# A change to a kernel

A Trainium2 kernel in Tile. Each change is traced through the code before it is run; then its result is given, and at the end why.

## The inputs

The reference program's inputs, by name, type and shape:

~~~text
L0_attn_a_x: float32 [2, 2048, 512]
L0_attn_a_W_rvk: float32 [1536, 512]
L0_attn_a_W_out: float32 [512, 512]
L0_attn_a_time_decay: float32 [512]
L0_attn_a_time_first: float32 [512]
L0_attn_b_in_proj_w: float32 [2048, 512]
L0_attn_b_conv_w: float32 [1024, 1, 4]
L0_attn_b_conv_b: float32 [1024]
L0_attn_b_x_proj_w: float32 [160, 1024]
L0_attn_b_dt_proj_w: float32 [1024, 128]
L0_attn_b_dt_proj_b: float32 [1024]
L0_attn_b_A_log: float32 [1024, 16]
L0_attn_b_D_param: float32 [1024]
L0_attn_b_out_proj_w: float32 [512, 1024]
L0_ffn_lut: float32 [16]
L0_ffn_gate_idx: int32 [1376, 512]
L0_ffn_up_idx: int32 [1376, 512]
L0_ffn_down_idx: int32 [512, 1376]
~~~

## The kernel

This version passes the check below.

~~~python
from contextlib import ExitStack
import concourse.bass as bass
import concourse.tile as tile
from concourse import mybir
from concourse.masks import make_identity
from concourse._compat import with_exitstack
F32 = mybir.dt.float32
I32 = mybir.dt.int32
AF = mybir.ActivationFunctionType
ALU = mybir.AluOpType
PSUM = bass.MemoryType.PSUM
DRAM = bass.MemoryType.DRAM
P = 128
NTOK = 4096
SEQ = 2048
C = 512
KC = C // P
FF = 1376
NF = (FF + P - 1) // P
NLUT = 16
DI = 1024
ND = DI // P
NS = 16
RK = 128
KCONV = 4
EPS = 1e-5
TA = 512
TB = 256
SLOTS = 32
NQ = NS // 4
def rows(i):
    return min(P, FF - i * P)
class Line:
    def __init__(self):
        self.items = []
    def at(self, t, fn, *args):
        self.items.append((t, len(self.items), fn, args))
    def emit(self):
        for _, _, fn, args in sorted(self.items, key=lambda item: item[:2]):
            fn(*args)
@with_exitstack
def block_kernel(ctx: ExitStack, tc: tile.TileContext, a: dict, out: bass.AP):
    nc = tc.nc
    V, S, G, PE = nc.vector, nc.scalar, nc.gpsimd, nc.tensor
    const = ctx.enter_context(tc.tile_pool(name="const", bufs=1))
    dram = ctx.enter_context(tc.tile_pool(name="dram", bufs=1, space=DRAM))
    ident = const.tile([P, P], F32, name="ident")
    make_identity(nc, ident)
    mhalf = const.tile([P, 4], F32, name="mhalf")
    G.memset(mhalf, -0.5)
    lut = const.tile([P, NLUT], F32, name="lut")
    nc.sync.dma_start(lut, a["lut"].partition_broadcast(P))
    wff = [dram.tile([P, 3 * C], F32, name=f"wff{i}") for i in range(NF)]
    x1d = [dram.tile([TA, C], F32, name=f"x1d{i}") for i in range(NTOK // TA)]
    def layernorm_T(xt, n, xnT, small, new_xn, trp):
        st = small.tile([P, n, 6], F32, tag="st", name="st")
        mv = small.tile([P, n, 2], F32, tag="mv", name="mv")
        rs = small.tile([P, n, 1], F32, tag="rs", name="rs")
        for j in range(n):
            V.bn_stats(st[:, j, :], xt(j))
            V.bn_aggr(mv[:, j, :], st[:, j, :])
        G.tensor_scalar(rs, mv[:, :, 1:2], EPS, None, ALU.add)
        G.tensor_tensor(rs[:, :, 0], rs[:, :, 0], mhalf[:, :n], ALU.pow)
        for j in range(n):
            xn = new_xn()
            V.tensor_scalar(xn, xt(j), mv[:, j, 0:1], rs[:, j, :], ALU.subtract, ALU.mult)
            tr = trp.tile([P, KC, P], F32, tag="mm", name="tr")
            for k in range(KC):
                PE.transpose(tr[:, k, :], xn[:, k * P : (k + 1) * P], ident)
            S.copy(xnT[:, :, j * P : (j + 1) * P], tr)
    with ExitStack() as pa:
        wpool = pa.enter_context(tc.tile_pool(name="a_w", bufs=1))
        xp = pa.enter_context(tc.tile_pool(name="a_x", bufs=2))
        xnp = pa.enter_context(tc.tile_pool(name="a_xn", bufs=2))
        small = pa.enter_context(tc.tile_pool(name="a_small", bufs=2))
        carp = pa.enter_context(tc.tile_pool(name="a_car", bufs=2))
        wk = pa.enter_context(tc.tile_pool(name="a_wk", bufs=11))
        lp = pa.enter_context(tc.tile_pool(name="a_lut", bufs=1))
        mmp = pa.enter_context(tc.tile_pool(name="a_mm", bufs=5, space=PSUM))
        lkp = pa.enter_context(tc.tile_pool(name="a_lk", bufs=3, space=PSUM))
        wcol = wpool.tile([P, KC], F32, name="wcol")
        ucol = wpool.tile([P, KC], F32, name="ucol")
        nc.sync.dma_start(wcol, a["time_decay"])
        nc.sync.dma_start(ucol, a["time_first"])
        S.activation(wcol, wcol, AF.Exp)
        V.tensor_scalar(wcol, wcol, -1.0, None, ALU.mult)
        wu = wpool.tile([P, KC], F32, name="wu")
        nwu = wpool.tile([P, KC], F32, name="nwu")
        V.tensor_tensor(wu, wcol, ucol, ALU.add)
        V.tensor_scalar(nwu, wu, -1.0, None, ALU.mult)
        wrvk = wpool.tile([P, KC, 3 * C], F32, name="wrvk")
        wout = wpool.tile([P, KC, C], F32, name="wout")
        def load_x(i):
            xt = xp.tile([P, TA // P, C], F32, tag="x", name="x")
            nc.sync.dma_start(
                xt, a["x"][i * TA : (i + 1) * TA, :].rearrange("(j p) c -> p j c", p=P)
            )
            return xt
        first = load_x(0)
        for k in range(KC):
            nc.sync.dma_start(wrvk[:, k, :], a["w_rvk"][k * P : (k + 1) * P, :])
        nc.sync.dma_start(wout, a["w_out"].rearrange("(k p) d -> p k d", p=P))
        poly = wpool.tile([P, NLUT], I32, name="poly")
        V.tensor_copy(poly, lut.bitcast(I32))
        for k in range(4):
            half = poly.rearrange("p (a t b) -> p a t b", t=2, b=1 << k)
            V.tensor_tensor(half[:, :, 1, :], half[:, :, 1, :], half[:, :, 0, :], ALU.bitwise_xor)
        def lookup(i):
            def it(name, bufs=1):
                return lp.tile([P, 3 * C], I32, tag=name, name=name, bufs=bufs)
            ix = it("ix", 2)
            nc.sync.dma_start(ix, a["idx"][i])
            m = [it(f"m{k}") for k in range(4)]
            for k in range(4):
                V.tensor_scalar(m[k], ix, 31 - k, 31, ALU.logical_shift_left,
                                ALU.arith_shift_right)
            m01 = it("m01")
            V.tensor_tensor(m01, m[0], m[1], ALU.bitwise_and)
            def low(to, hi):
                c = [poly[:, 4 * hi + i : 4 * hi + i + 1] for i in range(4)]
                V.tensor_scalar(to, m[0], c[1], c[0], ALU.bitwise_and, ALU.bitwise_xor)
                V.scalar_tensor_tensor(to, m[1], c[2], to, ALU.bitwise_and, ALU.bitwise_xor)
                V.scalar_tensor_tensor(to, m01, c[3], to, ALU.bitwise_and, ALU.bitwise_xor)
            g, t = it("g"), it("t", 2)
            low(t, 3)
            V.tensor_tensor(t, t, m[2], ALU.bitwise_and)
            low(g, 2)
            V.tensor_tensor(t, t, g, ALU.bitwise_xor)
            V.tensor_tensor(t, t, m[3], ALU.bitwise_and)
            low(g, 1)
            V.tensor_tensor(g, g, m[2], ALU.bitwise_and)
            V.tensor_tensor(t, t, g, ALU.bitwise_xor)
            low(g, 0)
            V.tensor_tensor(t, t, g, ALU.bitwise_xor)
            nc.sync.dma_start(wff[i], t.bitcast(F32))
        BF16 = mybir.dt.bfloat16
        rest = wpool.tile([P, NLUT], F32, name="rest")
        wide = wpool.tile([P, NLUT], F32, name="wide")
        V.tensor_copy(rest, lut)
        pieces = wpool.tile([P, 3, NLUT, P], BF16, name="pieces")
        for q in range(3):
            piece = wpool.tile([P, NLUT], BF16, name=f"piece{q}")
            V.tensor_copy(piece, rest)
            V.tensor_copy(wide, piece)
            V.tensor_tensor(rest, rest, wide, ALU.subtract)
            for j in range(NLUT):
                S.activation(pieces[:, q, j, :], ident, AF.Copy, scale=wide[:, j : j + 1])
        def lookup_pe(i):
            ix = lp.tile([P, 3 * C], I32, tag="ix", name="ix", bufs=2)
            nc.sync.dma_start(ix, a["idx"][i])
            ixb = lp.tile([P, 3 * C], BF16, tag="ixb", name="ixb", bufs=1)
            S.copy(ixb, ix)
            w = [lkp.tile([P, C], F32, tag="lk", name="lk") for _ in range(3)]
            for j in range(NLUT):
                one = lp.tile([P, 3 * C], BF16, tag="one", name="one", bufs=3)
                V.tensor_scalar(one, ixb, float(j), None, ALU.is_equal)
                for q in range(3):
                    for b in range(3):
                        PE.matmul(w[b], lhsT=pieces[:, q, j, :], rhs=one[:, b * C : (b + 1) * C],
                                  start=(j == 0 and q == 0), stop=(j == NLUT - 1 and q == 2))
            t = lp.tile([P, 3 * C], I32, tag="t", name="t", bufs=2)
            for b in range(3):
                S.copy(t.bitcast(F32)[:, b * C : (b + 1) * C], w[b])
            nc.sync.dma_start(wff[i], t.bitcast(F32))
        nchunk = NTOK // TA
        car = None
        for ci in range(nchunk):
            xt = first if ci == 0 else load_x(ci)
            xnT = xp.tile([P, KC, TA], F32, tag="xnT", name="xnT")
            layernorm_T(lambda j: xt[:, j, :], TA // P, xnT, small,
                        lambda: xnp.tile([P, C], F32, tag="xn", name="xn"), mmp)
            yT = xp.tile([P, KC, TA], F32, tag="yT", name="yT", bufs=1)
            for c in range(KC):
                def proj(which):
                    ps = mmp.tile([P, TA], F32, tag="mm", name="ps")
                    lo = which * C + c * P
                    for k in range(KC):
                        PE.matmul(ps, lhsT=wrvk[:, k, lo : lo + P], rhs=xnT[:, k, :],
                                  start=(k == 0), stop=(k == KC - 1))
                    return ps
                def t(name):
                    return wk.tile([P, TA], F32, tag="wk", name=name)
                k_ps, r_ps, v_ps = proj(2), proj(0), proj(1)
                w1 = wcol[:, c : c + 1]
                er = t("er")
                S.activation(er, r_ps, AF.Exp, scale=-1.0)
                st3 = wk.tile([P, 3, TA + 1], F32, tag="opq", name="opq", bufs=2)
                o, pp, qq = (st3[:, d, :] for d in range(3))
                if ci % (SEQ // TA) == 0:
                    V.memset(o[:, 0:1], -1e38)
                    V.memset(pp[:, 0:1], 0.0)
                    V.memset(qq[:, 0:1], 0.0)
                else:
                    S.copy(st3[:, :, 0], car[:, :, c])
                if c == 0:
                    nxt = carp.tile([P, 3, KC], F32, tag="car", name="car")
                old, new = slice(0, TA), slice(1, TA + 1)
                V.tensor_tensor_scan(o[:, new], w1.to_broadcast([P, TA]), k_ps, o[:, 0:1],
                                     ALU.add, ALU.max)
                e = t("e")
                V.scalar_tensor_tensor(e, o[:, old], w1, k_ps, ALU.add, ALU.subtract)
                a2, aa = (mmp.tile([P, TA], F32, tag="mm", name=n) for n in ("a2", "aa"))
                b2, bb, aaS = t("b2"), t("bb"), t("aaS")
                S.activation(b2, e, AF.Relu)
                S.activation(b2, b2, AF.Exp, scale=-1.0)
                S.activation(a2, e, AF.Relu, scale=-1.0)
                S.activation(a2, a2, AF.Exp, scale=-1.0)
                S.activation(bb, e, AF.Relu, bias=nwu[:, c : c + 1])
                S.activation(bb, bb, AF.Exp, scale=-1.0)
                S.activation(aaS, e, AF.Relu, bias=wu[:, c : c + 1], scale=-1.0)
                S.activation(aaS, aaS, AF.Exp, scale=-1.0)
                S.copy(aa, aaS)
                bv, vb = t("bv"), t("vb")
                V.tensor_tensor(bv, b2, v_ps, ALU.mult)
                V.tensor_tensor(vb, bb, v_ps, ALU.mult)
                V.tensor_tensor_scan(pp[:, new], a2, bv, pp[:, 0:1], ALU.mult, ALU.add)
                V.tensor_tensor_scan(qq[:, new], a2, b2, qq[:, 0:1], ALU.mult, ALU.add)
                S.copy(nxt[:, :, c], st3[:, :, TA])
                G.tensor_tensor(aaS, aaS, pp[:, old], ALU.mult)
                G.tensor_tensor(vb, aaS, vb, ALU.add)
                V.tensor_tensor(aa, aa, qq[:, old], ALU.mult)
                V.tensor_tensor(aa, aa, bb, ALU.add)
                V.scalar_tensor_tensor(aa, er, 1.0, aa, ALU.add, ALU.mult)
                V.reciprocal(aa, aa)
                V.tensor_tensor(yT[:, c, :], vb, aa, ALU.mult)
            car = nxt
            for j in range(TA // P):
                po = mmp.tile([P, C], F32, tag="mm", name="po")
                for k in range(KC):
                    PE.matmul(po, lhsT=yT[:, k, j * P : (j + 1) * P], rhs=wout[:, k, :],
                              start=(k == 0), stop=(k == KC - 1))
                V.tensor_tensor(xt[:, j, :], xt[:, j, :], po, ALU.add)
            nc.sync.dma_start(x1d[ci].rearrange("(j p) c -> p j c", p=P), xt)
            for i in range(NF * ci // nchunk, NF * (ci + 1) // nchunk):
                (lookup_pe if i % 2 else lookup)(i)
    with ExitStack() as pb:
        wpool = pb.enter_context(tc.tile_pool(name="b_w", bufs=1))
        xp = pb.enter_context(tc.tile_pool(name="b_x", bufs=8))
        wgup = pb.enter_context(tc.tile_pool(name="b_wgu", bufs=4))
        wsp = pb.enter_context(tc.tile_pool(name="b_ws", bufs=8))
        tp = pb.enter_context(tc.tile_pool(name="b_T", bufs=4))
        hp = pb.enter_context(tc.tile_pool(name="b_h", bufs=13))
        up = pb.enter_context(tc.tile_pool(name="b_u", bufs=2))
        dp = pb.enter_context(tc.tile_pool(name="b_d", bufs=2))
        dbp = pb.enter_context(tc.tile_pool(name="b_db", bufs=6))
        bcp = pb.enter_context(tc.tile_pool(name="b_bc", bufs=2))
        sgp = pb.enter_context(tc.tile_pool(name="b_sg", bufs=3))
        wk = pb.enter_context(tc.tile_pool(name="b_wk", bufs=2))
        small = pb.enter_context(tc.tile_pool(name="b_small", bufs=2))
        bcd_p = pb.enter_context(tc.tile_pool(name="b_bcd", bufs=2, space=DRAM))
        mmp = pb.enter_context(tc.tile_pool(name="b_mm", bufs=3, space=PSUM))
        yp = pb.enter_context(tc.tile_pool(name="b_y", bufs=2, space=PSUM))
        dap = pb.enter_context(tc.tile_pool(name="b_dA", bufs=3, space=PSUM))
        cw = wpool.tile([P, ND, KCONV], F32, name="cw")
        cb = wpool.tile([P, ND], F32, name="cb")
        dtb = wpool.tile([P, ND], F32, name="dtb")
        dcol = wpool.tile([P, ND], F32, name="dcol")
        acol = wpool.tile([P, ND, NS], F32, name="acol")
        for tl, nm in ((cw, "conv_w"), (cb, "conv_b"), (dtb, "dt_b"), (dcol, "D"), (acol, "A_log")):
            nc.sync.dma_start(tl, a[nm])
        S.activation(acol, acol, AF.Exp)
        V.tensor_scalar(acol, acol, -1.0, None, ALU.mult)
        diag = wpool.tile([P, ND, P], F32, name="diag")
        for c in range(ND):
            V.tensor_scalar(diag[:, c, :], ident, dcol[:, c : c + 1], None, ALU.mult)
        hst = wpool.tile([P, ND, NS], F32, name="hst")
        cst = wpool.tile([P, ND, KCONV - 1], F32, name="cst")
        wxp = wpool.tile([P, ND, RK + 2 * NS], F32, name="wxp")
        wdt = wpool.tile([P, DI], F32, name="wdt")
        nc.sync.dma_start(wxp, a["x_proj"].rearrange("(k p) d -> p k d", p=P))
        nc.sync.dma_start(wdt, a["dt_proj"])
        nchunk = NTOK // TB
        NJ = TB // P
        line = Line()
        xs = {}
        def mm(name="ps"):
            return mmp.tile([P, 2, TB], F32, tag="mm", name=name)
        def small_w(src):
            w = wsp.tile([P, C], F32, tag="w", name="w")
            nc.sync.dma_start(w, src)
            return w
        def load_x(ci):
            xs[ci] = []
            for j in range(NJ):
                x1 = xp.tile([P, C], F32, tag="x", name="x")
                r = (ci * TB + j * P) % TA
                nc.sync.dma_start(x1, x1d[(ci * TB + j * P) // TA][r : r + P, :])
                xs[ci].append(x1)
        def store_x(ci):
            for j in range(NJ):
                r = ci * TB + j * P
                nc.sync.dma_start(out[r : r + P, :], xs[ci][j])
            del xs[ci]
        def ln(t, ci, box):
            def stats():
                box["xnT"] = tp.tile([P, KC, TB], F32, tag="xnT", name="xnT")
                st = small.tile([P, NJ, 6], F32, tag="st", name="st")
                mv = small.tile([P, NJ, 2], F32, tag="mv", name="mv")
                rs = small.tile([P, NJ, 1], F32, tag="rs", name="rs")
                for j in range(NJ):
                    V.bn_stats(st[:, j, :], xs[ci][j])
                    V.bn_aggr(mv[:, j, :], st[:, j, :])
                G.tensor_scalar(rs, mv[:, :, 1:2], EPS, None, ALU.add)
                G.tensor_tensor(rs[:, :, 0], rs[:, :, 0], mhalf[:, :NJ], ALU.pow)
                box["mv"], box["rs"] = mv, rs
            def scale(j):
                box["xn", j] = wk.tile([P, C], F32, tag="xn", name="xn")
                V.tensor_scalar(box["xn", j], xs[ci][j], box["mv"][:, j, 0:1], box["rs"][:, j, :],
                                ALU.subtract, ALU.mult)
            def turn(j):
                tr = mmp.tile([P, KC, P], F32, tag="mm", name="tr")
                for k in range(KC):
                    PE.transpose(tr[:, k, :], box["xn", j][:, k * P : (k + 1) * P], ident)
                S.copy(box["xnT"][:, :, j * P : (j + 1) * P], tr)
            line.at(t, stats)
            for j in range(NJ):
                line.at(t + 0.7 + 0.1 * j, scale, j)
                line.at(t + 1.0 + 0.1 * j, turn, j)
        def residual(t, dt, ci, n, lhsT, rhs, loads):
            po = []
            def first():
                for j in range(NJ):
                    po.append(mmp.tile([P, C], F32, tag="mm", name="po"))
            def one(i):
                for j in range(NJ):
                    PE.matmul(po[j], lhsT=lhsT(i)[:, j * P : (j + 1) * P], rhs=rhs(i),
                              start=(i == 0), stop=(i == n - 1))
            def add(j):
                V.tensor_tensor(xs[ci][j], xs[ci][j], po[j], ALU.add)
            line.at(t, first)
            for i in range(n):
                line.at(t + dt * i - 4.0, loads, i)
                line.at(t + dt * i + 0.01, one, i)
            for j in range(NJ):
                line.at(t + dt * n + 0.2, add, j)
        def feed_forward(t, dt, td, dtd, ci):
            box, hT, wgu, wd, ps = {}, {}, {}, {}, {}
            ln(t - 1.8, ci, box)
            def load(i):
                wgu[i] = wgup.tile([P, 2, KC, P], F32, tag="wgu", name="wgu")
                nc.sync.dma_start(wgu[i].rearrange("p a k f -> p (a k f)"), wff[i][:, : 2 * C])
            def product(i):
                m = rows(i)
                ps[i] = mm()
                for j in range(2):
                    for k in range(KC):
                        PE.matmul(ps[i][:m, j, :], lhsT=wgu[i][:, j, k, :m], rhs=box["xnT"][:, k, :],
                                  start=(k == 0), stop=(k == KC - 1))
            def gate(i):
                m = rows(i)
                hT[i] = hp.tile([P, TB], F32, tag="hT", name="hT")
                S.activation(hT[i][:m], ps[i][:m, 0, :], AF.Silu)
                V.tensor_tensor(hT[i][:m], hT[i][:m], ps[i][:m, 1, :], ALU.mult)
            def load_d(i):
                wd[i] = small_w(wff[i][:, 2 * C :])
            for i in range(NF):
                ti = t + dt * i
                line.at(ti - 2.5 * max(1.0, dt), load, i)
                line.at(ti, product, i)
                line.at(t + dt * min(i | 1, NF - 1) + 0.75, gate, i)
            residual(td, dtd, ci, NF, lambda i: hT[i][: rows(i)], lambda i: wd[i][: rows(i)], load_d)
        def front(t, ci, box):
            ln(t - 1.8, ci, box)
            wi, xin, ps = {}, {}, {}
            def load(c):
                wi[c] = small_w(a["in_proj"][c])
            def product(cp):
                ps[cp] = mm()
                for j in range(2):
                    w = wi[2 * cp + j].rearrange("p (k f) -> p k f", k=KC)
                    for k in range(KC):
                        PE.matmul(ps[cp][:, j, :], lhsT=w[:, k, :], rhs=box["xnT"][:, k, :],
                                  start=(k == 0), stop=(k == KC - 1))
            def copy(cp):
                two = slice(2 * cp, 2 * cp + 2)
                x = xin[cp] = wk.tile([P, 2, TB + KCONV - 1], F32, tag="xin", name="xin")
                if ci % (SEQ // TB) == 0:
                    G.memset(x[:, :, : KCONV - 1], 0.0)
                else:
                    S.copy(x[:, :, : KCONV - 1], cst[:, two, :])
                S.copy(x[:, :, KCONV - 1 :], ps[cp])
                S.copy(cst[:, two, :], x[:, :, TB:])
                for j in range(2):
                    c = 2 * cp + j
                    S.activation(ps[cp][:, j, :], ps[cp][:, j, :], AF.Identity,
                                 bias=cb[:, c : c + 1], scale=cw[:, c, KCONV - 1 : KCONV])
            def taps(cp, j):
                c = 2 * cp + j
                for i in range(KCONV - 1):
                    V.scalar_tensor_tensor(ps[cp][:, j, :], xin[cp][:, j, i : i + TB],
                                           cw[:, c, i : i + 1], ps[cp][:, j, :], ALU.mult, ALU.add)
            def unit(cp):
                if cp == 0:
                    box["u"] = up.tile([P, ND, TB], F32, tag="u", name="u")
                S.activation(box["u"][:, 2 * cp : 2 * cp + 2, :], ps[cp], AF.Silu)
            for cp in range(ND // 2):
                tc_ = t + 1.6 * cp
                for j in range(2):
                    line.at(tc_ - 4.0 + 0.5 * j, load, 2 * cp + j)
                line.at(tc_, product, cp)
                line.at(tc_ + 0.7, copy, cp)
                for j in range(2):
                    line.at(tc_ + 1.1 + 0.5 * j, taps, cp, j)
                line.at(t + 1.6 * cp + 2.3, unit, cp)
            def x_product():
                p2 = mm()
                for j, (lo, m) in enumerate(((0, RK), (RK, 2 * NS))):
                    for c in range(ND):
                        PE.matmul(p2[:m, j, :], lhsT=wxp[:, c, lo : lo + m], rhs=box["u"][:, c, :],
                                  start=(c == 0), stop=(c == ND - 1))
                bcs = wk.tile([2 * NS, TB], F32, tag="bcs", name="bcs", bufs=1)
                S.copy(bcs, p2[: 2 * NS, 1, :])
                box["dtl"] = wk.tile([P, TB], F32, tag="dtl", name="dtl")
                S.copy(box["dtl"], p2[:, 0, :])
                box["bcd"] = bcd_p.tile([2 * NS, TB], F32, tag="bcd", name="bcd")
                nc.sync.dma_start(box["bcd"], bcs)
            line.at(t + 7.8, x_product)
            step_size(t + 9.5, box, 0)
            step_size(t + SLOTS / 2 + 9.5, box, 1)
        def step_size(t, box, half):
            ps, w1, lt = {}, {}, {}
            def product(q):
                if q == 0:
                    box["dl", half] = dp.tile([P, 4, TB], F32, tag="dl", name="dl")
                    box["du", half] = dp.tile([P, 4, TB], F32, tag="du", name="du")
                dl = box["dl", half]
                ps[q] = mm()
                for j in range(2):
                    c = 4 * half + 2 * q + j
                    PE.matmul(ps[q][:, j, :], lhsT=wdt[:, c * P : (c + 1) * P], rhs=box["dtl"],
                              start=True, stop=True)
                for j in range(2):
                    c = 4 * half + 2 * q + j
                    S.activation(dl[:, 2 * q + j, :], ps[q][:, j, :], AF.Relu, bias=dtb[:, c : c + 1])
                    S.activation(ps[q][:, j, :], ps[q][:, j, :], AF.Abs, bias=dtb[:, c : c + 1])
            def grow(q):
                S.activation(ps[q], ps[q], AF.Exp, scale=-1.0)
                w1[q] = wk.tile([P, 2, TB], F32, tag="w1", name="w1")
                S.activation(w1[q], ps[q], AF.Identity, bias=1.0)
            def log(q):
                lt[q] = wk.tile([P, 2, TB], F32, tag="lt", name="lt")
                S.activation(lt[q], w1[q], AF.Ln)
                V.scalar_tensor_tensor(w1[q], w1[q], 1.0, ps[q], ALU.subtract, ALU.subtract)
            def close(q):
                two = slice(2 * q, 2 * q + 2)
                dl, du = box["dl", half], box["du", half]
                G.tensor_tensor(dl[:, two, :], dl[:, two, :], lt[q], ALU.add)
                G.tensor_tensor(dl[:, two, :], dl[:, two, :], w1[q], ALU.subtract)
                G.tensor_tensor(du[:, two, :], dl[:, two, :],
                                box["u"][:, 4 * half + 2 * q : 4 * half + 2 * q + 2, :], ALU.mult)
            for q in range(2):
                line.at(t + 0.4 * q, product, q)
                line.at(t + 1.2 + 0.1 * q, grow, q)
                line.at(t + 1.8 + 0.1 * q, log, q)
                line.at(t + 2.6 + 0.6 * q, close, q)
        def scan(t, ci, box):
            y, sg, bs, cs, db, wi = {}, {}, {}, {}, {}, {}
            def load(half, q):
                for w, to in ((0, bs), (1, cs)):
                    b = to[half, q] = bcp.tile([P, 4, TB], F32, tag=f"bc{w}", name=f"bc{w}")
                    r = w * NS + 4 * q
                    nc.sync.dma_start(b, box["bcd"][r : r + 4, :].partition_broadcast(P))
            def load_g(c):
                wi[c] = small_w(a["in_proj"][ND + c])
            def gate(cp):
                ps = mm()
                for j in range(2):
                    w = wi[2 * cp + j].rearrange("p (k f) -> p k f", k=KC)
                    for k in range(KC):
                        PE.matmul(ps[:, j, :], lhsT=w[:, k, :], rhs=box["xnT"][:, k, :],
                                  start=(k == 0), stop=(k == KC - 1))
                wi["ps", cp] = ps
            def unit(cp):
                sg[cp] = sgp.tile([P, 2, TB], F32, tag="sg", name="sg")
                S.activation(sg[cp], wi["ps", cp], AF.Silu)
            def start_y(cp):
                y[cp] = yp.tile([P, 2, TB], F32, tag="y", name="y")
                for j in range(2):
                    c = 2 * cp + j
                    PE.matmul(y[cp][:, j, :], lhsT=diag[:, c, :], rhs=box["u"][:, c, :],
                              start=(j == 0), stop=False, skip_group_check=True)
            def grow(half, q, c4):
                d = db[half, q, c4] = dbp.tile([P, 4, TB], F32, tag="db", name="db")
                G.tensor_tensor(d, box["du", half][:, c4, :].unsqueeze(1).to_broadcast([P, 4, TB]),
                                bs[half, q], ALU.mult)
            def decay(half, q, c4, m):
                h = db[half, q, c4, m] = dap.tile([P, 2, TB], F32, tag="dA", name="h")
                for n in range(2):
                    col = 4 * q + 2 * m + n
                    S.activation(h[:, n, :], box["dl", half][:, c4, :], AF.Exp,
                                 scale=acol[:, 4 * half + c4, col : col + 1])
            def run(half, q, c4, m):
                h, d, c = db[half, q, c4, m], db[half, q, c4], 4 * half + c4
                for n in range(2):
                    col = 4 * q + 2 * m + n
                    first = 0.0 if ci % (SEQ // TB) == 0 else hst[:, c, col : col + 1]
                    V.tensor_tensor_scan(h[:, n, :], h[:, n, :], d[:, 2 * m + n, :], first,
                                         ALU.mult, ALU.add)
                two = slice(2 * m, 2 * m + 2)
                V.tensor_tensor(d[:, two, :], h, cs[half, q][:, two, :], ALU.mult)
            def keep(half, q, c4, m):
                h, c, col = db[half, q, c4, m], 4 * half + c4, 4 * q + 2 * m
                S.copy(hst[:, c, col : col + 2], h[:, :, TB - 1])
            def fold(half, q, c4):
                d = db[half, q, c4]
                G.tensor_tensor(d[:, 0:2, :], d[:, 0:2, :], d[:, 2:4, :], ALU.add)
                G.tensor_tensor(d[:, 0, :], d[:, 0, :], d[:, 1, :], ALU.add)
            def total(half, q, c4):
                c = 4 * half + c4
                PE.matmul(y[c // 2][:, c % 2, :], lhsT=ident, rhs=db[half, q, c4][:, 0, :],
                          start=False, stop=(q == NQ - 1 and c % 2 == 1), skip_group_check=True)
            def close(cp):
                V.tensor_tensor(box["u"][:, 2 * cp : 2 * cp + 2, :], sg[cp], y[cp], ALU.mult)
            for half in range(2):
                th = t + half * SLOTS / 2
                for cp in (2 * half, 2 * half + 1):
                    o = cp % 2
                    for j in range(2):
                        line.at(th - 5.0 + o + 0.4 * j, load_g, 2 * cp + j)
                    line.at(th - 1.0 + 1.5 * o, gate, cp)
                    line.at(th + 1.5, unit, cp)
                    line.at(th + 2.0 + 0.1 * o, start_y, cp)
                    line.at(th + SLOTS / 2 + 1.9 + o, close, cp)
                for q in range(NQ):
                    line.at(th + 4 * q - 4.0, load, half, q)
                    for c4 in range(4):
                        s, k = th + 4 * q + c4, (half, q, c4)
                        line.at(s - 2.0, grow, *k)
                        for m in range(2):
                            line.at(s - 1.1 + 0.5 * m, decay, *k, m)
                            line.at(s + 0.5 * m, run, *k, m)
                            line.at(s + 0.5 * m + 0.6, keep, *k, m)
                        line.at(s + 1.7, fold, *k)
                        line.at(s + 2.9, total, *k)
        def project(t, dt, ci, box):
            wo = {}
            def load(c):
                wo[c] = small_w(a["out_proj"][c * P : (c + 1) * P, :])
            residual(t, dt, ci, ND, lambda c: box["u"][:, c, :], lambda c: wo[c], load)
        for w in range(-1, nchunk + 1):
            t = SLOTS * w
            if w + 1 < nchunk:
                line.at(t - 6.0, load_x, w + 1)
                feed_forward(t + 0.3, 0.72, t + 8.6, 0.25, w + 1)
                boxes = {} if w < 0 else boxes
                boxes[w + 1] = {}
                front(t + 13.4, w + 1, boxes[w + 1])
            if 0 <= w < nchunk:
                scan(t, w, boxes[w])
            if w > 0:
                project(t + 4.6, 0.3, w - 1, boxes[w - 1])
                feed_forward(t + 13.0, 1.2, t + 27.0, 0.25, w - 1)
                line.at(t + 30.5, store_x, w - 1)
        line.emit()
def kernel(**inputs):
    import numpy as np
    import concourse.bacc as bacc
    from concourse.bass_utils import run_bass_kernel_spmd
    def get(name):
        return np.asarray(inputs[name])
    def slices(v, n):
        v = np.pad(v, ((0, 0), (0, n * P - v.shape[1])))
        v = v.reshape(v.shape[0] // P, P, n, P).transpose(2, 1, 0, 3)
        return v.reshape(n, P, -1)
    def cols(v):
        v = v.reshape(v.shape[0] // P, P, *v.shape[1:])
        return np.swapaxes(v, 0, 1)
    x = get("L0_attn_a_x")
    arrays = {
        "x": x.reshape(NTOK, C),
        "w_rvk": get("L0_attn_a_W_rvk").T,
        "w_out": get("L0_attn_a_W_out").T,
        "time_decay": cols(get("L0_attn_a_time_decay")),
        "time_first": cols(get("L0_attn_a_time_first")),
        "in_proj": slices(get("L0_attn_b_in_proj_w").T, 2 * ND),
        "conv_w": cols(get("L0_attn_b_conv_w").reshape(DI, KCONV)),
        "conv_b": cols(get("L0_attn_b_conv_b")),
        "x_proj": get("L0_attn_b_x_proj_w").T,
        "dt_proj": get("L0_attn_b_dt_proj_w").T,
        "dt_b": cols(get("L0_attn_b_dt_proj_b")),
        "A_log": cols(get("L0_attn_b_A_log")),
        "D": cols(get("L0_attn_b_D_param")),
        "out_proj": get("L0_attn_b_out_proj_w").T,
        "lut": get("L0_ffn_lut").reshape(1, NLUT),
        "idx": np.concatenate(
            [slices(get("L0_ffn_gate_idx").T, NF), slices(get("L0_ffn_up_idx").T, NF),
             np.pad(get("L0_ffn_down_idx").T, ((0, NF * P - FF), (0, 0))).reshape(NF, P, C)],
            axis=2,
        ),
    }
    nc = bacc.Bacc("TRN2", target_bir_lowering=False, num_devices=1)
    given, args = {}, {}
    for name, v in arrays.items():
        v = np.ascontiguousarray(v)
        given[f"in_{name}"] = v
        args[name] = nc.dram_tensor(
            f"in_{name}", v.shape, mybir.dt.from_np(v.dtype), kind="ExternalInput"
        ).ap()
    out = nc.dram_tensor("out_x", (NTOK, C), F32, kind="ExternalOutput").ap()
    with tile.TileContext(nc) as tc:
        block_kernel(tc, args, out)
    r = run_bass_kernel_spmd(nc, [given], core_ids=[0])
    return r.results[0]["out_x"].reshape(x.shape)
~~~

## The check

Each version is built for the chip and then run in the instruction-level simulator with its race detector on. The run must end, and the outputs must be finite and agree with the reference within bounds. A version can fail by a data race, a semaphore race, a deadlock, NaN or inf, wrong values, a read of memory that it has not written, or a refusal by the build. The simulator fills memory that was never written with NaN and refuses most reads of bytes that still belong to an earlier tile. Tile gives a tile its slot at its first write; tiles of one tag take their slots in the order in which the code first writes them, while other ready work may be reordered; a deadlock over slots is found when the kernel is built. The race detector takes semaphore waits and drains, with what follows from them, as order. Queue order serves between TensorE's matmuls and transposes, except in the row-tile case below; on another engine it does not order a compute instruction's write after an earlier compute instruction's read, whatever the distance. It also counts as data races, when nothing orders them, two engines on one PSUM bank and 32-partition quadrant, reads included; two matmuls from different row tiles of one tiling mode into one bank and quadrant; and two Pool instructions in which different Q7 cores both read or both write the same 16 partitions, the cores being counted from each operand's start partition. A wait on an engine's compute instruction covers its earlier compute instructions. Most reads of SBUF or PSUM bytes last written under another tensor's name are refused, padding included.

## Change 1, to the kernel above

~~~diff
--- before.py
+++ after.py
@@ -234,15 +234,15 @@
             for i in range(NF * ci // nchunk, NF * (ci + 1) // nchunk):
                 (lookup_pe if i % 2 else lookup)(i)
     with ExitStack() as pb:
+        NWS, LEAD = 18, 8.0
         wpool = pb.enter_context(tc.tile_pool(name="b_w", bufs=1))
         xp = pb.enter_context(tc.tile_pool(name="b_x", bufs=8))
-        wgup = pb.enter_context(tc.tile_pool(name="b_wgu", bufs=4))
-        wsp = pb.enter_context(tc.tile_pool(name="b_ws", bufs=8))
+        wsp = pb.enter_context(tc.tile_pool(name="b_ws", bufs=NWS))
         tp = pb.enter_context(tc.tile_pool(name="b_T", bufs=4))
-        hp = pb.enter_context(tc.tile_pool(name="b_h", bufs=13))
+        hp = pb.enter_context(tc.tile_pool(name="b_h", bufs=7))
         up = pb.enter_context(tc.tile_pool(name="b_u", bufs=2))
         dp = pb.enter_context(tc.tile_pool(name="b_d", bufs=2))
-        dbp = pb.enter_context(tc.tile_pool(name="b_db", bufs=6))
+        dbp = pb.enter_context(tc.tile_pool(name="b_db", bufs=7))
         bcp = pb.enter_context(tc.tile_pool(name="b_bc", bufs=2))
         sgp = pb.enter_context(tc.tile_pool(name="b_sg", bufs=3))
         wk = pb.enter_context(tc.tile_pool(name="b_wk", bufs=2))
@@ -260,9 +260,6 @@
             nc.sync.dma_start(tl, a[nm])
         S.activation(acol, acol, AF.Exp)
         V.tensor_scalar(acol, acol, -1.0, None, ALU.mult)
-        diag = wpool.tile([P, ND, P], F32, name="diag")
-        for c in range(ND):
-            V.tensor_scalar(diag[:, c, :], ident, dcol[:, c : c + 1], None, ALU.mult)
         hst = wpool.tile([P, ND, NS], F32, name="hst")
         cst = wpool.tile([P, ND, KCONV - 1], F32, name="cst")
         wxp = wpool.tile([P, ND, RK + 2 * NS], F32, name="wxp")
@@ -271,14 +268,35 @@
         nc.sync.dma_start(wdt, a["dt_proj"])
         nchunk = NTOK // TB
         NJ = TB // P
+        GATES = 1.4, 2.05, 24.7, 27.3
+        FRONT = 5.3, 5.95, 7.3, 8.0
+        F2 = 8.7, 9.8, 12.4, 13.7, 15.0, 16.0
+        F1 = 20.7, 22.0, 23.4, 25.4, 26.7, 28.7
         line = Line()
         xs = {}
         def mm(name="ps"):
             return mmp.tile([P, 2, TB], F32, tag="mm", name=name)
-        def small_w(src):
-            w = wsp.tile([P, C], F32, tag="w", name="w")
-            nc.sync.dma_start(w, src)
-            return w
+        class Stream:
+            def __init__(self):
+                self.wanted = []
+            def piece(self, first, last, src):
+                box = {}
+                self.wanted.append((first, len(self.wanted), last, src, box))
+                return box
+            def lay(self):
+                self.wanted.sort(key=lambda p: p[:2])
+                free = []
+                for n, (first, _, last, src, box) in enumerate(self.wanted):
+                    t = first - LEAD
+                    if n >= NWS:
+                        t = max(t, max(free[: n - NWS + 1]) + 0.001)
+                    assert t < first, (n, t, first)
+                    free.append(last)
+                    line.at(t, self.load, src, box)
+            def load(self, src, box):
+                box["w"] = wsp.tile([P, C], F32, tag="w", name="w")
+                nc.sync.dma_start(box["w"], src)
+        stream = Stream()
         def load_x(ci):
             xs[ci] = []
             for j in range(NJ):
@@ -302,11 +320,14 @@
                     V.bn_aggr(mv[:, j, :], st[:, j, :])
                 G.tensor_scalar(rs, mv[:, :, 1:2], EPS, None, ALU.add)
                 G.tensor_tensor(rs[:, :, 0], rs[:, :, 0], mhalf[:, :NJ], ALU.pow)
-                box["mv"], box["rs"] = mv, rs
+                nrs = small.tile([P, NJ, 1], F32, tag="nrs", name="nrs")
+                G.tensor_scalar(nrs, rs, -1.0, None, ALU.mult)
+                box["mv"], box["rs"], box["nrs"] = mv, rs, nrs
             def scale(j):
                 box["xn", j] = wk.tile([P, C], F32, tag="xn", name="xn")
-                V.tensor_scalar(box["xn", j], xs[ci][j], box["mv"][:, j, 0:1], box["rs"][:, j, :],
-                                ALU.subtract, ALU.mult)
+                nm = small.tile([P, 1], F32, tag=f"nm{j}", name="nm")
+                S.activation(nm, box["mv"][:, j, 0:1], AF.Copy, scale=box["nrs"][:, j, :])
+                S.activation(box["xn", j], xs[ci][j], AF.Identity, bias=nm, scale=box["rs"][:, j, :])
             def turn(j):
                 tr = mmp.tile([P, KC, P], F32, tag="mm", name="tr")
                 for k in range(KC):
@@ -316,60 +337,77 @@
             for j in range(NJ):
                 line.at(t + 0.7 + 0.1 * j, scale, j)
                 line.at(t + 1.0 + 0.1 * j, turn, j)
-        def residual(t, dt, ci, n, lhsT, rhs, loads):
+        def residual(t, dt, ci, n, lhsT, src):
             po = []
+            w = [stream.piece(t + dt * i, t + dt * i + 0.01, src(i)) for i in range(n)]
             def first():
                 for j in range(NJ):
                     po.append(mmp.tile([P, C], F32, tag="mm", name="po"))
             def one(i):
+                lw = lhsT(i)
+                m = lw.shape[0]
                 for j in range(NJ):
-                    PE.matmul(po[j], lhsT=lhsT(i)[:, j * P : (j + 1) * P], rhs=rhs(i),
+                    PE.matmul(po[j], lhsT=lw[:, j * P : (j + 1) * P], rhs=w[i]["w"][:m],
                               start=(i == 0), stop=(i == n - 1))
             def add(j):
                 V.tensor_tensor(xs[ci][j], xs[ci][j], po[j], ALU.add)
             line.at(t, first)
             for i in range(n):
-                line.at(t + dt * i - 4.0, loads, i)
-                line.at(t + dt * i + 0.01, one, i)
+                line.at(t + dt * i + 0.005, one, i)
             for j in range(NJ):
-                line.at(t + dt * n + 0.2, add, j)
-        def feed_forward(t, dt, td, dtd, ci):
-            box, hT, wgu, wd, ps = {}, {}, {}, {}, {}
-            ln(t - 1.8, ci, box)
-            def load(i):
-                wgu[i] = wgup.tile([P, 2, KC, P], F32, tag="wgu", name="wgu")
-                nc.sync.dma_start(wgu[i].rearrange("p a k f -> p (a k f)"), wff[i][:, : 2 * C])
-            def product(i):
-                m = rows(i)
-                ps[i] = mm()
-                for j in range(2):
+                line.at(t + dt * n + 0.1, add, j)
+        def feed_forward(t_ln, times, td, dtd, ci):
+            box, hT, ps = {}, {}, {}
+            ln(t_ln, ci, box)
+            def product(w, m, to):
+                w = w["w"].rearrange("p (k f) -> p k f", k=KC)
+                for k in range(KC):
+                    PE.matmul(to[:m], lhsT=w[:, k, :m], rhs=box["xnT"][:, k, :],
+                              start=(k == 0), stop=(k == KC - 1))
+            def half(i, j, w):
+                if i + 1 < NF:
+                    ps[i, j] = mm("pgu"[j : j + 2])
+                    for n in range(2):
+                        product(w[n], P, ps[i, j][:, n, :])
+                else:
+                    if j == 0:
+                        ps[i, 0] = ps[i, 1] = mm()
+                    product(w[0], rows(i), ps[i, j][:, j, :])
+            def gate(i):
+                h = hp.tile([P, 2, TB], F32, tag="hT", name="hT")
+                hT[i], hT[i + 1] = h[: rows(i), 0, :], h[:, 1, :]
+                if i + 1 < NF:
+                    S.activation(h, ps[i, 0], AF.Silu)
+                else:
+                    m = rows(i)
+                    S.activation(h[:m, 0, :], ps[i, 0][:m, 0, :], AF.Silu)
+                ps[i, "h"] = h
+            def close(i):
+                h = ps[i, "h"]
+                if i + 1 < NF:
+                    V.tensor_tensor(h, h, ps[i, 1], ALU.mult)
+                else:
+                    m = rows(i)
+                    V.tensor_tensor(h[:m, 0, :], h[:m, 0, :], ps[i, 0][:m, 1, :], ALU.mult)
+            for i, ti in zip(range(0, NF, 2), times):
+                d = 0.65 if i + 1 < NF else 0.3
+                for j in range(2):
+                    tj = ti + d * j
+                    w = [stream.piece(tj, tj + 0.01, wff[i + n][:, j * C : (j + 1) * C])
+                         for n in range(min(2, NF - i))]
+                    line.at(tj + 0.005, half, i, j, w)
+                line.at(ti + d + 0.25, gate, i)
+                line.at(ti + 2 * d + 0.15, close, i)
+            residual(td, dtd, ci, NF, lambda i: hT[i], lambda i: wff[i][:, 2 * C :])
+        def front(t_ln, times, tx, ci, box):
+            ln(t_ln, ci, box)
+            xin, ps = {}, {}
+            def product(cp, w):
+                ps[cp] = mm()
+                for j in range(2):
+                    wj = w[j]["w"].rearrange("p (k f) -> p k f", k=KC)
                     for k in range(KC):
-                        PE.matmul(ps[i][:m, j, :], lhsT=wgu[i][:, j, k, :m], rhs=box["xnT"][:, k, :],
-                                  start=(k == 0), stop=(k == KC - 1))
-            def gate(i):
-                m = rows(i)
-                hT[i] = hp.tile([P, TB], F32, tag="hT", name="hT")
-                S.activation(hT[i][:m], ps[i][:m, 0, :], AF.Silu)
-                V.tensor_tensor(hT[i][:m], hT[i][:m], ps[i][:m, 1, :], ALU.mult)
-            def load_d(i):
-                wd[i] = small_w(wff[i][:, 2 * C :])
-            for i in range(NF):
-                ti = t + dt * i
-                line.at(ti - 2.5 * max(1.0, dt), load, i)
-                line.at(ti, product, i)
-                line.at(t + dt * min(i | 1, NF - 1) + 0.75, gate, i)
-            residual(td, dtd, ci, NF, lambda i: hT[i][: rows(i)], lambda i: wd[i][: rows(i)], load_d)
-        def front(t, ci, box):
-            ln(t - 1.8, ci, box)
-            wi, xin, ps = {}, {}, {}
-            def load(c):
-                wi[c] = small_w(a["in_proj"][c])
-            def product(cp):
-                ps[cp] = mm()
-                for j in range(2):
-                    w = wi[2 * cp + j].rearrange("p (k f) -> p k f", k=KC)
-                    for k in range(KC):
-                        PE.matmul(ps[cp][:, j, :], lhsT=w[:, k, :], rhs=box["xnT"][:, k, :],
+                        PE.matmul(ps[cp][:, j, :], lhsT=wj[:, k, :], rhs=box["xnT"][:, k, :],
                                   start=(k == 0), stop=(k == KC - 1))
             def copy(cp):
                 two = slice(2 * cp, 2 * cp + 2)
@@ -393,15 +431,13 @@
                 if cp == 0:
                     box["u"] = up.tile([P, ND, TB], F32, tag="u", name="u")
                 S.activation(box["u"][:, 2 * cp : 2 * cp + 2, :], ps[cp], AF.Silu)
-            for cp in range(ND // 2):
-                tc_ = t + 1.6 * cp
-                for j in range(2):
-                    line.at(tc_ - 4.0 + 0.5 * j, load, 2 * cp + j)
-                line.at(tc_, product, cp)
-                line.at(tc_ + 0.7, copy, cp)
-                for j in range(2):
-                    line.at(tc_ + 1.1 + 0.5 * j, taps, cp, j)
-                line.at(t + 1.6 * cp + 2.3, unit, cp)
+            for cp, tp_ in enumerate(times):
+                w = [stream.piece(tp_, tp_ + 0.01, a["in_proj"][2 * cp + j]) for j in range(2)]
+                line.at(tp_ + 0.005, product, cp, w)
+                line.at(tp_ + 0.7, copy, cp)
+                for j in range(2):
+                    line.at(tp_ + 0.95 + 0.35 * j, taps, cp, j)
+                line.at(tp_ + 1.75, unit, cp)
             def x_product():
                 p2 = mm()
                 for j, (lo, m) in enumerate(((0, RK), (RK, 2 * NS))):
@@ -414,9 +450,7 @@
                 S.copy(box["dtl"], p2[:, 0, :])
                 box["bcd"] = bcd_p.tile([2 * NS, TB], F32, tag="bcd", name="bcd")
                 nc.sync.dma_start(box["bcd"], bcs)
-            line.at(t + 7.8, x_product)
-            step_size(t + 9.5, box, 0)
-            step_size(t + SLOTS / 2 + 9.5, box, 1)
+            line.at(tx, x_product)
         def step_size(t, box, half):
             ps, w1, lt = {}, {}, {}
             def product(q):
@@ -453,32 +487,24 @@
                 line.at(t + 1.2 + 0.1 * q, grow, q)
                 line.at(t + 1.8 + 0.1 * q, log, q)
                 line.at(t + 2.6 + 0.6 * q, close, q)
-        def scan(t, ci, box):
+        def scan(t, gates, ci, box):
             y, sg, bs, cs, db, wi = {}, {}, {}, {}, {}, {}
             def load(half, q):
                 for w, to in ((0, bs), (1, cs)):
                     b = to[half, q] = bcp.tile([P, 4, TB], F32, tag=f"bc{w}", name=f"bc{w}")
                     r = w * NS + 4 * q
                     nc.sync.dma_start(b, box["bcd"][r : r + 4, :].partition_broadcast(P))
-            def load_g(c):
-                wi[c] = small_w(a["in_proj"][ND + c])
-            def gate(cp):
+            def gate(cp, w):
                 ps = mm()
                 for j in range(2):
-                    w = wi[2 * cp + j].rearrange("p (k f) -> p k f", k=KC)
+                    wj = w[j]["w"].rearrange("p (k f) -> p k f", k=KC)
                     for k in range(KC):
-                        PE.matmul(ps[:, j, :], lhsT=w[:, k, :], rhs=box["xnT"][:, k, :],
+                        PE.matmul(ps[:, j, :], lhsT=wj[:, k, :], rhs=box["xnT"][:, k, :],
                                   start=(k == 0), stop=(k == KC - 1))
-                wi["ps", cp] = ps
+                wi[cp] = ps
             def unit(cp):
                 sg[cp] = sgp.tile([P, 2, TB], F32, tag="sg", name="sg")
-                S.activation(sg[cp], wi["ps", cp], AF.Silu)
-            def start_y(cp):
-                y[cp] = yp.tile([P, 2, TB], F32, tag="y", name="y")
-                for j in range(2):
-                    c = 2 * cp + j
-                    PE.matmul(y[cp][:, j, :], lhsT=diag[:, c, :], rhs=box["u"][:, c, :],
-                              start=(j == 0), stop=False, skip_group_check=True)
+                S.activation(sg[cp], wi[cp], AF.Silu)
             def grow(half, q, c4):
                 d = db[half, q, c4] = dbp.tile([P, 4, TB], F32, tag="db", name="db")
                 G.tensor_tensor(d, box["du", half][:, c4, :].unsqueeze(1).to_broadcast([P, 4, TB]),
@@ -507,20 +533,25 @@
                 G.tensor_tensor(d[:, 0, :], d[:, 0, :], d[:, 1, :], ALU.add)
             def total(half, q, c4):
                 c = 4 * half + c4
+                if q == 0 and c % 2 == 0:
+                    y[c // 2] = yp.tile([P, 2, TB], F32, tag="y", name="y")
                 PE.matmul(y[c // 2][:, c % 2, :], lhsT=ident, rhs=db[half, q, c4][:, 0, :],
-                          start=False, stop=(q == NQ - 1 and c % 2 == 1), skip_group_check=True)
+                          start=(q == 0 and c % 2 == 0), stop=(q == NQ - 1 and c % 2 == 1),
+                          skip_group_check=True)
             def close(cp):
+                for j in range(2):
+                    c = 2 * cp + j
+                    V.scalar_tensor_tensor(y[cp][:, j, :], box["u"][:, c, :], dcol[:, c : c + 1],
+                                           y[cp][:, j, :], ALU.mult, ALU.add)
                 V.tensor_tensor(box["u"][:, 2 * cp : 2 * cp + 2, :], sg[cp], y[cp], ALU.mult)
             for half in range(2):
                 th = t + half * SLOTS / 2
                 for cp in (2 * half, 2 * half + 1):
-                    o = cp % 2
-                    for j in range(2):
-                        line.at(th - 5.0 + o + 0.4 * j, load_g, 2 * cp + j)
-                    line.at(th - 1.0 + 1.5 * o, gate, cp)
-                    line.at(th + 1.5, unit, cp)
-                    line.at(th + 2.0 + 0.1 * o, start_y, cp)
-                    line.at(th + SLOTS / 2 + 1.9 + o, close, cp)
+                    tg = gates[cp]
+                    w = [stream.piece(tg, tg + 0.01, a["in_proj"][ND + 2 * cp + j]) for j in range(2)]
+                    line.at(tg + 0.005, gate, cp, w)
+                    line.at(tg + 0.8, unit, cp)
+                    line.at(th + SLOTS / 2 + 0.2 + 1.9 * (cp % 2), close, cp)
                 for q in range(NQ):
                     line.at(th + 4 * q - 4.0, load, half, q)
                     for c4 in range(4):
@@ -533,25 +564,33 @@
                         line.at(s + 1.7, fold, *k)
                         line.at(s + 2.9, total, *k)
         def project(t, dt, ci, box):
-            wo = {}
-            def load(c):
-                wo[c] = small_w(a["out_proj"][c * P : (c + 1) * P, :])
-            residual(t, dt, ci, ND, lambda c: box["u"][:, c, :], lambda c: wo[c], load)
-        for w in range(-1, nchunk + 1):
+            residual(t, dt, ci, ND, lambda c: box["u"][:, c, :],
+                     lambda c: a["out_proj"][c * P : (c + 1) * P, :])
+        boxes = {}
+        for w in range(-2, nchunk + 1):
             t = SLOTS * w
-            if w + 1 < nchunk:
-                line.at(t - 6.0, load_x, w + 1)
-                feed_forward(t + 0.3, 0.72, t + 8.6, 0.25, w + 1)
-                boxes = {} if w < 0 else boxes
+            if 0 <= w < nchunk:
+                scan(t, [t + g for g in GATES], w, boxes[w])
+                step_size(t + 9.3, boxes[w], 1)
+            if w > 0:
+                project(t + 2.7, 0.32, w - 1, boxes[w - 1])
+                feed_forward(t + 5.4, [t + f for f in F2], t + 16.5, 0.33, w - 1)
+                line.at(t + 20.5, store_x, w - 1)
+            if w == 0:
+                line.at(t - 1.0, load_x, 1)
+                feed_forward(t - 0.5, [t + 1.2 + 1.31 * i for i in range(6)], t + 9.0, 0.33, 1)
+            if -1 <= w < nchunk - 1:
                 boxes[w + 1] = {}
-                front(t + 13.4, w + 1, boxes[w + 1])
-            if 0 <= w < nchunk:
-                scan(t, w, boxes[w])
-            if w > 0:
-                project(t + 4.6, 0.3, w - 1, boxes[w - 1])
-                feed_forward(t + 13.0, 1.2, t + 27.0, 0.25, w - 1)
-                line.at(t + 30.5, store_x, w - 1)
-        line.emit()
+                late = 9.0 if w == 0 else 0.0
+                front(t + 2.6 + 1.1 * late, [t + f + late for f in FRONT], t + 11.0 + late, w + 1,
+                      boxes[w + 1])
+                step_size(t + 22.0 + 0.2 * late, boxes[w + 1], 0)
+            if w != -1 and w + 2 < nchunk:
+                line.at(t + 18.0, load_x, w + 2)
+                feed_forward(t + 18.8, [t + f for f in F1], t + 29.5, 0.33, w + 2)
+        stream.lay()
+        with tc.manual_schedule():
+            line.emit()
 def kernel(**inputs):
     import numpy as np
     import concourse.bacc as bacc
~~~

### Trace

1. Hunks in order.
- Pools: `wgup` goes, `b_ws` 8 to 18 slots, `hp` 13 to 7, `dbp` 6 to 7. PSUM stays `b_mm` 3, `b_y` 2, `b_dA` 3, eight banks.
- `diag` goes.
- `GATES`, `FRONT`, `F2`, `F1` and `Stream` are new; weight tiles of tag `w` load at computed times.
- `ln`: adds `nrs` and `nm`; the scale moves to ScalarE.
- `residual`, `feed_forward`: new times, paired `hT`, tiles `pg` and `gu` of tag `mm`.
- `front`, `scan`: explicit times; `start_y` goes, `total` starts `y`, and `close` adds D·u.
- Main loop from w=-2, `late` for w=0, and `line.emit()` inside `tc.manual_schedule()`.

2. Space: `wsp` grows 20 KiB, `dbp` 4 and `hp` 1, while `wgup` gives back 16 and `diag` 4. That is about 5 KiB of growth on roughly 189 KiB, against 208 usable.

3. `ln`: is `nm` = -mean·rs? `nm` comes from `AF.Copy` with `scale=nrs`, and `nrs` is `rs * -1` written by GpSimd in `stats`, before `scale`. Then `Identity` with `bias=nm, scale=rs` gives (x-mean)·rs. Values agree, and all bias and scale operands are [P,1] in SBUF.

4. `y` accumulation: the first matmul has `start=(q == 0 and c % 2 == 0)` and clears the bits of the bank. For odd c at q=0 the bits of columns 256..511 are clear, so it overwrites. The pair is the only open group in its bank. `close` then writes `y[cp][:, j, :]` on VectorE after the last `total` (th+15+2.9 against th+16+2.1 for the odd pair; for the even pair, c4=1, th+13+2.9=th+15.9 against th+16.2). One PSUM tensor input and one SBUF input are read, and the dtype is fp32. Closed.

5. `hT` last tile: `rows(10)` = 1376-1280 = 96, and gate, close and the matmul all use 96 partitions. `hT[11]` is never read. The tile of `wff` is fully written in phase A. Nothing unwritten is read.

6. `Stream.lay`: for n≥18, the load is placed after `max(free[: n - NWS + 1])`. So in emission order, 18 slots are never exceeded. This placement matters where emission order is kept, which is what `manual_schedule` names; its body is not printed. Does tag `mm`, with three slots, get the same care? `mm` has no such assertion, so its lifetimes must be counted.

7. w=0, first trip of `scan`, times relative to t=0. `feed_forward(t - 0.5, ..., t + 9.0, 0.33, 1)` runs its `residual` at 9.0. `one(0)` at 9.005 gives both `po` tiles their slots. They end at `add`, 9.0+0.33·11+0.1 = 12.73, and need PE work up to `one(10)` at 12.305. The previous `mm` tile, i=10 at 7.755, is finished at 7.75+0.75 = 8.5. So two of three slots are held through 12.73.

8. `step_size(t + 9.3, boxes[w], 1)`, w=0: `product(0)` at 9.3 takes the third slot as `ps[0]`. `product(1)` at 9.7 writes `ps[1]`, the fourth tile. Who frees a slot? `ps[0]` is last read by `log(0)` at 9.3+1.8 = 11.1, which needs `grow(0)` at 10.5. Both `po` need `one(i)` up to 12.305.

9. Can `log(0)` come first when queues keep emission order? TensorE stands at the `ps[1]` matmul. ScalarE has the Relu and Abs of `product(1)` (9.7) before the Exp of `grow(0)` (10.5), and those read `ps[1]`. So `grow(0)` waits for `ps[1]`, `ps[1]` waits for a slot, the `ps[0]` slot waits for `grow(0)`, and the `po` slots wait for matmuls behind `ps[1]` on TensorE. The cycle is closed even if only the per-engine order is fixed.

10. Did an earlier place already exceed three? At w=0: `pg` 1.205 to 2.1, gate tile 0 1.405 to 2.2, `gu` 1.855 to 2.65, gate tile 1 first written at 2.055. That is four, with the release by ScalarE at 2.1. Kept per engine, ScalarE reaches 2.1 without anything from TensorE past 2.055, so this one resolves; kept as one global order, it already blocks.

11. Middle trip, w=1. `step_size` tiles live 9.3 to 11.1 and 9.7 to 11.2. `gu` of F2[1]=9.8 lives 10.455 to 11.25. `x_product` at 11.0 asks for a fourth. Its copies on ScalarE precede `activation(lt[q], w1[q], AF.Ln)` at 11.1. VectorE's write of `w1[q]` must follow that read, and the `gu` close at 11.25 is behind it on VectorE. A second cycle of the same kind, repeated in steady windows.

12. Would free reordering dissolve it? The removed plain `line.emit()` let other ready work overtake, so `grow(0)` could run ahead of `product(1)`'s activations. The new `with tc.manual_schedule():` takes that away as named; only its unseen meaning leaves room.

13. Remaining places: `boxes` is set at w=-1 before w=0 uses `boxes[0]`. `xs` holds at most four chunks' pairs in 8 slots. `dl` and `du` alternate halves with 2 slots. `x1d` and `wff` are DRAM tiles with tracked accesses. No earlier fault appears there.

14. Weighing: values and operands look right, and space fits. The slot cycle in `mm` at w=0, time 9.7, does not depend on timing once the emission order holds, and it would be met at build time, before any simulation. Forecast: deadlock over PSUM slots of tag `mm`.

Verdict before the run: it deadlocks (chance of passing: 22 in 100).

### Result

The version deadlocked.

~~~text
DeadlockException: Deadlock detected!
Tile w_4194 (needed by I-4195, InstDMACopy from kernel.py::298) is waiting for a slot of tag 'w' (without tag= or offset=, a tile's tag is its name) of pool 'b_ws' (bufs=18); all of that tag's slots are held by w_4071, w_4073, w_4075, w_4077, w_4079, w_4081, w_4083, w_4085, w_4087, w_4089, w_4091, w_4093, w_4095, w_4097, w_4103, w_4105, w_4107, w_4109.
Tile h_4157 (needed by I-4158, InstActivation from kernel.py::516) is waiting for a slot of tag 'dA' of pool 'b_dA' (bufs=3); all of that tag's slots are held by h_4113, h_4122, h_4137.
If the tiles on a line above must be live at the same time, raise bufs= for their tag or give some of them another tag.
  line 639, in kernel: with tile.TileContext(nc) as tc:
~~~

## Trying a fix

h_4157 waits at the activation of decay for the three dA slots of h_4113, h_4122 and h_4137. decay writes h every 0.5 from s - 1.1; keep reads it at s + 0.5m + 0.6. At w=0 the writes fall at -1.1, -0.6, -0.1 and 0.4, but the first keep at 0.6, behind the fourth write on ScalarE. manual_schedule fixes that order. w_4194 likely only follows: its slot needs the matmuls after the blocked S.copy of xnT. One repair is to keep at most three tiles live in emission order; an earlier keep does, without another bank. Steps 8 to 11 show the same slip in mm; steady F1 also has four at 22.655. At w=0 the front statistics at 12.5 precede the residual add at 12.73, so they read old x. Those times are mended too.

~~~diff
--- before.py
+++ after.py
@@ -272,5 +272,5 @@
         FRONT = 5.3, 5.95, 7.3, 8.0
         F2 = 8.7, 9.8, 12.4, 13.7, 15.0, 16.0
-        F1 = 20.7, 22.0, 23.4, 25.4, 26.7, 28.7
+        F1 = 20.7, 22.9, 24.2, 25.4, 26.7, 28.7
         line = Line()
         xs = {}
@@ -561,5 +561,5 @@
                             line.at(s - 1.1 + 0.5 * m, decay, *k, m)
                             line.at(s + 0.5 * m, run, *k, m)
-                            line.at(s + 0.5 * m + 0.6, keep, *k, m)
+                            line.at(s + 0.5 * m + 0.3, keep, *k, m)
                         line.at(s + 1.7, fold, *k)
                         line.at(s + 2.9, total, *k)
@@ -572,5 +572,5 @@
             if 0 <= w < nchunk:
                 scan(t, [t + g for g in GATES], w, boxes[w])
-                step_size(t + 9.3, boxes[w], 1)
+                step_size(t + (11.1 if w else 7.9), boxes[w], 1)
             if w > 0:
                 project(t + 2.7, 0.32, w - 1, boxes[w - 1])
@@ -579,11 +579,11 @@
             if w == 0:
                 line.at(t - 1.0, load_x, 1)
-                feed_forward(t - 0.5, [t + 1.2 + 1.31 * i for i in range(6)], t + 9.0, 0.33, 1)
+                feed_forward(t - 0.5, [t + 1.6 + 1.23 * i for i in range(6)], t + 9.75, 0.28, 1)
             if -1 <= w < nchunk - 1:
                 boxes[w + 1] = {}
                 late = 9.0 if w == 0 else 0.0
-                front(t + 2.6 + 1.1 * late, [t + f + late for f in FRONT], t + 11.0 + late, w + 1,
+                front(t + 2.6 + 1.16 * late, [t + f + late for f in FRONT], t + 11.0 + late, w + 1,
                       boxes[w + 1])
-                step_size(t + 22.0 + 0.2 * late, boxes[w + 1], 0)
+                step_size(t + 21.6, boxes[w + 1], 0)
             if w != -1 and w + 2 < nchunk:
                 line.at(t + 18.0, load_x, w + 2)
~~~

Each h now lives 1.4 against three writes in 1.5, so dA holds three. Recounted in emission order, mm holds at most three in every window; at w=0 the step size ends at 9.8, with the po tiles starting at 9.755. The late statistics come at 13.04, after the add at 12.93. Half 1 closes its first du at 13.7, before grow at 14.0. No space is added. The remaining risk is a data race or an uncounted tag. Chance of passing: 80 in 100.

The patched version passed the check.

The run confirms that the new times build and pass together; no hunk ran alone, and the patched version was not run on a chip. That the `mm` cycles of steps 7 to 9 and of step 11 and the front's early statistics had to be mended is recounted, not shown by a run. For the check the patch cures the fault and keeps the manual schedule. In emission order `keep` now follows its `run` by 0.3 instead of 0.6.

## Why change 1 failed

Under a fixed order per engine, the (bufs+1)th first write of a tag must not stand ahead of the release that it needs on the same engine. The rule comes from the message and the name `manual_schedule`, whose body is not printed. Before the change, the plain `line.emit()` let a ready `keep` overtake.

A second rule concerns values: Tile takes dependences from program order, so outside `tile_critical` a reader of a tile's already written bytes that is emitted before a later write of them gets the old bytes, with no race.

On a chip. The build stops while the instructions are being ordered, so no program exists and nothing reaches a chip.

The trace in hindsight. The outcome was reached by a wrong cause: step 14 says "deadlock over PSUM slots of tag `mm`", but the message names `dA` and `w`. Steps 6 and 12 had the deciding mechanism, fixed emission order, partly as a guess from an unseen body; the result supports it. Step 1 noted `b_dA` 3 and no step counted it. Step 13's "No earlier fault appears there" is false for `dA`.

Step 14's "values and operands look right" also misses a fault: with `late` 9.0 the front's statistics stood ahead of the residual add of the same chunk. Step 7 had computed the 12.73 of that add and did not compare it with the front.

The `mm` cycles of steps 7 to 9 and of step 11 recount correctly but come later and were not run by themselves. The patched version has neither: the `step_size` of half 1 starts at 7.9 in window 0 and at 11.1 in the other windows, after `x_product` at 11.0.

To carry over. When a change fixes the issue order of a hand-timed kernel, compare for every pool tag, unchanged ones included, the time of the (bufs+1)th first write with the last use of the first tile. If every release that could free a slot follows that write on the same engine, or waits for something behind it, the slots form a cycle. Then compare each reader's time with the write whose value it needs.
